# A change to a kernel

A Trainium2 kernel in Tile. Each change is traced through the code before it is run; then its result is given, and at the end why.

## The inputs

From the reference program:

~~~python
kernel_name = 'mk_conv_seq_d2_conv_nchw128_68a323'
~~~

The reference program's inputs, by name, type and shape:

~~~text
x: float32 [4, 128, 128, 128]
L0_conv_ln1_g: float32 [128]
L0_conv_ln1_b: float32 [128]
L0_conv_w_qkv: float32 [128, 384]
L0_conv_w_out: float32 [128, 128]
L0_conv_b_out: float32 [128]
L0_conv_ln2_g: float32 [128]
L0_conv_ln2_b: float32 [128]
L0_conv_w_p0: float32 [128, 256]
L0_conv_b_p0: float32 [256]
L0_conv_dw_k: float32 [256, 1, 5, 5]
L0_conv_bn_g: float32 [256]
L0_conv_bn_b: float32 [256]
L0_conv_w_p2: float32 [256, 128]
L0_conv_b_p2: float32 [128]
L1_conv_w1: float32 [128, 128, 3, 3]
L1_conv_w2: float32 [128, 128, 3, 3]
L1_conv_gamma1: float32 [128]
L1_conv_beta1: float32 [128]
L1_conv_gamma2: float32 [128]
L1_conv_beta2: float32 [128]
~~~

## The kernel

This version passes the check below. Parts that the changes do not touch are left out, as marked.

~~~python
from contextlib import ExitStack
import concourse.bass as bass
import concourse.tile as tile
from concourse import bass_isa, mybir
from concourse.masks import make_identity
from concourse._compat import with_exitstack
F32 = mybir.dt.float32
F8 = mybir.dt.float8e4
AF = mybir.ActivationFunctionType
ALU = mybir.AluOpType
AX = mybir.AxisListType
P = 128
HEADS = 4
HD = P // HEADS
RS = 16
STEP = RS - 2
NR = (P - RS) // STEP + 1
# ... lines 18 to 31 stand in the diff
def layers(
    ctx: ExitStack,
    tc: tile.TileContext,
    safe: bool,
    flag: bass.AP,
    x: bass.AP,
    ln1_g: bass.AP,
    ln1_b: bass.AP,
    w_qkv: bass.AP,
    w_out: bass.AP,
    b_out: bass.AP,
    ln2_g: bass.AP,
    ln2_b: bass.AP,
    w_p0: bass.AP,
    b_p0: bass.AP,
    dw_k: bass.AP,
    bn_g: bass.AP,
    bn_b: bass.AP,
    w_p2: bass.AP,
    b_p2: bass.AP,
    w1: bass.AP,
    w2: bass.AP,
    gamma1: bass.AP,
    beta1: bass.AP,
    gamma2: bass.AP,
    beta2: bass.AP,
    out: bass.AP,
):
    nc = tc.nc
    B = x.shape[0]
    PSUM = bass.MemoryType.PSUM
    tag = "s" if safe else "f"
    const = ctx.enter_context(tc.tile_pool(name=f"const_{tag}", bufs=1))
    dram = ctx.enter_context(
# ... lines 66 to 72 stand in the diff
        t = const.tile([P, n], F32, name=name)
        nc.sync.dma_start(out=t, in_=v.rearrange("(h p) -> p h", p=P))
        return t
    nc.scalar.preload_act_table_set("natural_log_exp_and_others")
    ident = const.tile([P, P], F32, name="ident")
    make_identity(nc, ident)
    avg = const.tile([P, P], F32, name="avg")
    nc.vector.memset(avg, 1.0 / P)
    center = const.tile([P, P], F32, name="center")
    nc.vector.tensor_scalar(center, ident, -1.0 / P, None, ALU.add)
    ones = const.tile([P, HD], F32, name="ones")
    nc.vector.memset(ones, 1.0)
    eps_t = const.tile([P, 1], F32, name="eps_t")
    nc.vector.memset(eps_t, LN_EPS)
    mhalf = const.tile([P, 2], F32, name="mhalf")
    nc.vector.memset(mhalf, -0.5)
    wqkv = const.tile([P, 3 * P], F32, name="wqkv")
    nc.sync.dma_start(out=wqkv, in_=w_qkv)
    g1, b1 = vector(ln1_g, "g1"), vector(ln1_b, "b1")
    wo = const.tile([P, P], F32, name="wo")
    nc.sync.dma_start(out=wo, in_=w_out)
    bo = vector(b_out, "bo")
    g2, b2 = vector(ln2_g, "g2"), vector(ln2_b, "b2")
# ... lines 96 to 103 stand in the diff
    bp2 = vector(b_p2, "bp2")
    ga1, be1 = vector(gamma1, "ga1"), vector(beta1, "be1")
    ga2, be2 = vector(gamma2, "ga2"), vector(beta2, "be2")
    with (
        tc.tile_pool(name=f"prep_{tag}", bufs=1) as prep,
        tc.tile_pool(name=f"ps_p_{tag}", bufs=1, space=PSUM) as ps_p,
    ):
        nc.vector.tensor_scalar(wqkv[:, :P], wqkv[:, :P], float(HD) ** -0.5, None, ALU.mult)
        pb = ps_p.tile([P, 8], F32, name="pb")
        qb = const.tile([P, 1], F32, name="qb")
        nc.tensor.matmul(pb[:, 0:1], wqkv[:, :P], b1, start=True, stop=True)
        nc.vector.tensor_copy(qb, pb[:, 0:1])
        bv = prep.tile([P, 1], F32, name="bv")
        nc.tensor.matmul(pb[:, 1:2], wqkv[:, 2 * P :], b1, start=True, stop=True)
        nc.vector.tensor_copy(bv, pb[:, 1:2])
        nc.tensor.matmul(pb[:, 2:3], wo, bv, start=True, stop=True)
        nc.vector.tensor_tensor(bo, pb[:, 2:3], bo, ALU.add)
        for h in range(2):
            nc.tensor.matmul(pb[:, 3 + h : 4 + h], wp0[:, h, :], b2, start=True, stop=True)
        nc.vector.tensor_tensor(bp0, pb[:, 3:5], bp0, ALU.add)
        nc.vector.tensor_scalar(wqkv, wqkv, g1, None, ALU.mult)
        nc.vector.tensor_scalar(wp0, wp0, g2, None, ALU.mult)
        if not safe:
            sq = prep.tile([P, 2 * P], F32, name="sq")
            nc.vector.tensor_tensor(sq, wqkv[:, : 2 * P], wqkv[:, : 2 * P], ALU.mult)
            all1 = prep.tile([P, P], F32, name="all1")
            nc.vector.memset(all1, 1.0)
            pn = ps_p.tile([P, 2 * P], F32, name="pn")
            nc.tensor.matmul(pn, all1, sq, start=True, stop=True)
            norm = prep.tile([P, 2 * HEADS], F32, name="norm")
            nc.vector.tensor_reduce(
                norm, pn.rearrange("p (h d) -> p h d", d=HD), AX.X, ALU.add
            )
            mask = prep.tile([P, HEADS], F32, name="mask")
            nc.vector.tensor_reduce(
                mask, ident.rearrange("p (h d) -> p h d", d=HD), AX.X, ALU.add
            )
            qb2 = prep.tile([P, 1], F32, name="qb2")
            nc.vector.tensor_tensor(qb2, qb, qb, ALU.mult)
            nc.vector.tensor_scalar(mask, mask, qb2, None, ALU.mult)
            pq = ps_p.tile([P, HEADS], F32, name="pq")
            nc.tensor.matmul(pq, all1, mask, start=True, stop=True)
            bound = prep.tile([P, HEADS], F32, name="bound")
            nc.vector.tensor_scalar(bound, norm[:, :HEADS], float(P), None, ALU.mult)
            nc.vector.tensor_tensor(bound, pq, bound, ALU.add)
            nc.vector.tensor_tensor(bound, bound, norm[:, HEADS:], ALU.mult)
            top = prep.tile([P, 1], F32, name="top")
            nc.vector.tensor_reduce(top, bound, AX.X, ALU.max)
            nc.vector.tensor_scalar(
                flag, top[0:1, :], MAX_SCORE**2 / (2.0 * P), None, ALU.is_ge
            )
    wq, kscale = [], []
    with tc.tile_pool(name=f"wprep_{tag}", bufs=2) as wprep:
        for n, w in enumerate((w1, w2)):
            wf = wprep.tile([P, 9 * P], F32, name="wf")
            nc.sync.dma_start(out=wf, in_=w)
            am = wprep.tile([P, 1], F32, name="am")
            nc.vector.tensor_reduce(am, wf, AX.X, ALU.max, apply_absolute_value=True)
            alpha = wprep.tile([P, 1], F32, name="alpha")
            nc.gpsimd.partition_all_reduce(alpha, am, P, bass_isa.ReduceOp.max)
            nc.vector.tensor_scalar(alpha, alpha, 1e-12, None, ALU.add)
            ks = const.tile([P, 1], F32, name=f"kscale{n}")
            nc.vector.tensor_scalar(ks, alpha, 1.0 / 105.0, None, ALU.mult)
            ra = wprep.tile([P, 1], F32, name="ra")
            nc.vector.reciprocal(ra, alpha)
            nc.vector.tensor_scalar(wf, wf, ra, 1.0, ALU.mult, ALU.min)
            nc.vector.tensor_scalar(wf, wf, -1.0, 7.0, ALU.max, ALU.mult)
            nc.vector.tensor_scalar(wf, wf, ROUND, None, ALU.add)
            q = const.tile([P, 9, P], F8, name=f"wq{n}")
            nc.vector.tensor_scalar(
                q.rearrange("p t o -> p (t o)"), wf, ROUND, None, ALU.subtract, saturate=False
# ... lines 175 to 201 stand in the diff
                pc = ps_m.tile([P, 512], F32, name="pm")
                nc.tensor.matmul(pc[:, :n], center, src(), start=True, stop=True)
                sq = work.tile([P, 512], F32, name="sq")
                nc.scalar.activation(sq[:, :n], pc[:, :n], AF.Square)
                held["pc"], held["sq"] = pc, sq
            def tail():
                pv = ps_m.tile([P, 512], F32, name="pm")
                nc.tensor.matmul(pv[:, :n], avg, held["sq"][:, :n], start=True, stop=True)
                rstd = work.tile([P, 512], F32, name="rstd")
                nc.scalar.activation(rstd[:, :n], pv[:, :n], AF.Ln, bias=eps_t)
                nc.scalar.activation(rstd[:, :n], rstd[:, :n], AF.Exp, scale=-0.5)
                nc.vector.tensor_tensor(dst(), held["pc"][:, :n], rstd[:, :n], ALU.mult)
            return [head, tail]
        def rows_of(t, r, n):
            return t[:, r : r + n, :].rearrange("p r c -> p (r c)")
# ... lines 217 to 227 stand in the diff
                qs[t] = yp.tile([P, RS, P], F32, name="q")
                if i:
                    nc.gpsimd.tensor_copy(rows_of(qs[t], 0, 2), rows_of(qs[t - 1], RS - 2, 2))
                for held, name in ((yr, "yr"), (kr, "kr")):
                    held[t] = yp.tile([P, NR, RS, RS], F32, name=name)
                    if i:
                        nc.gpsimd.tensor_copy(
# ... lines 235 to 247 stand in the diff
                        pm = ps_m.tile([P, 512], F32, name="pm")
                        nc.tensor.matmul(
                            pm[:, : n * P], wqkv[:, m * P : (m + 1) * P], xh[:, : n * P],
                            start=True, stop=True,
                        )
                        if m:
                            nc.scalar.copy(kr[t][:, :, r : r + n, :], windows(pm, n))
                        else:
                            nc.scalar.activation(
                                rows_of(qs[t], r, n), pm[:, : n * P], AF.Identity, bias=qb
                            )
                steps.append(project)
            return steps
        def post_steps(t):
            b, i = bands[t]
            last = i == NR - 1
            rows = RS if last else STEP
            def begin():
                o = ob[t]
                if i:
                    nc.gpsimd.tensor_tensor(o[:, 0:2, :], o[:, 0:2, :], ob[t - 1][:, RS - 2 :, :], ALU.add)
# ... lines 269 to 297 stand in the diff
                    )
                    held["xf"] = xf
                def xn(n=n, held=held):
# ... lines 301 to 366 stand in the diff
            S = {}
            def begin():
                ob[t] = op.tile([P, RS, P], F32, name="ob")
            def queries(j, hs, r=0, n=RS):
                return qs[t][hs, r : r + n, j * STEP : j * STEP + RS]
            def region(src, j):
                return src[t][:, j].rearrange("p r c -> p (r c)")
            def values_in(j):
                pv = ps_m.tile([P, 2, P], F32, name="pm")
                for c in range(2):
                    nc.tensor.matmul(
                        pv[:, c, :], region(yr, j)[:, c * P : (c + 1) * P], wqkv[:, 2 * P :], start=True, stop=True
                    )
                v = attn_t.tile([P, 2, P], F32, name="v")
                nc.scalar.copy(v, pv)
                S["v", j] = v
            def scores(j):
                sc = [ps_s.tile([P, 2, 2, NT], F32, name=f"sc{p}") for p in range(2)]
                for kc in range(2):
                    for h in range(HEADS):
                        hs = slice(h * HD, (h + 1) * HD)
                        nc.tensor.matmul(
                            sc[h // 2][:, h % 2, kc, :].rearrange("p (r c) -> p r c", c=RS),
                            region(kr, j)[hs, kc * P : (kc + 1) * P], queries(j, hs),
                            start=True, stop=True,
                        )
                S["pt", j] = []
                for p in range(2):
                    pt = att.tile([P, 2, 2, NT], F32, name="pt")
                    nc.scalar.activation(pt, sc[p], AF.Exp)
                    S["pt", j].append(pt)
            def scores_safe(j):
                S["pt", j] = [att.tile([P, 2, 2, NT], F32, name="pt") for p in range(2)]
                qt = attn_t.tile([P, NT], F32, name="rd")
                nc.vector.tensor_copy(
                    qt.rearrange("p (r c) -> p r c", c=RS), queries(j, slice(0, P))
                )
                for h in range(HEADS):
                    hs = slice(h * HD, (h + 1) * HD)
                    sc = ps_s.tile([P, 2, 2, NT], F32, name=f"sc{h % 2}")
                    for c in range(2):
                        nc.tensor.matmul(
                            sc[:, 0, c, :],
                            qt[hs, c * P : (c + 1) * P], region(kr, j)[hs],
                            start=True, stop=True,
                        )
                    nmax = small.tile([P, 2], F32, name="nmax")
                    nc.vector.tensor_reduce(nmax, sc[:, 0], AX.X, ALU.max, negate=True)
                    pr = attn_t.tile([P, 2, NT], F32, name="pr")
                    den = small.tile([P, 2], F32, name="den")
                    for c in range(2):
                        nc.scalar.activation(
                            pr[:, c, :], sc[:, 0, c, :], AF.Exp, bias=nmax[:, c : c + 1],
# ... lines 420 to 422 left out
                    for c in range(2):
                        nc.gpsimd.tensor_scalar(
                            pr[:, c, :], pr[:, c, :], den[:, c : c + 1], 1.0, ALU.mult, ALU.mult
                        )
                    for kc in range(2):
                        for c in range(2):
                            nc.tensor.transpose(
                                sc[:, 1, kc, c * P : (c + 1) * P], pr[:, c, kc * P : (kc + 1) * P], ident
                            )
                    nc.scalar.copy(S["pt", j][h // 2][:, h % 2], sc[:, 1])
            def values(j):
                pt, v = S.pop(("pt", j)), S.pop(("v", j))
                po = ps_o.tile([P, 2, NT], F32, name="po")
                for m in range(1 if safe else 2):
                    for kc in range(2):
                        for h in range(HEADS):
                            hs = slice(h * HD, (h + 1) * HD)
                            nc.tensor.matmul(
                                po[hs, m, :], ones if m else v[:, kc, hs], pt[h // 2][:, h % 2, kc, :],
                                start=(kc == 0), stop=(kc == 1),
                            )
                o, po_ = ob[t], po[:, 0, :].rearrange("p (r c) -> p r c", c=RS)
                new = o[:, :, j * STEP + 2 if j else 0 : j * STEP + RS]
                part = attn_t.tile([P, RS, 2], F32, name="part")
                if safe:
                    nc.vector.tensor_copy(new, po_[:, :, 2 if j else 0 :])
                    if j:
                        nc.vector.tensor_copy(part, po_[:, :, 0:2])
                else:
                    rd = attn_t.tile([P, NT], F32, name="rd")
                    nc.vector.reciprocal(rd, po[:, 1, :])
                    rd_ = rd.rearrange("p (r c) -> p r c", c=RS)
                    nc.vector.tensor_tensor(new, po_[:, :, 2 if j else 0 :], rd_[:, :, 2 if j else 0 :], ALU.mult)
                    if j:
                        nc.vector.tensor_tensor(part, po_[:, :, 0:2], rd_[:, :, 0:2], ALU.mult)
                if j:
                    seam = o[:, :, j * STEP : j * STEP + 2]
                    nc.gpsimd.tensor_tensor(seam, seam, part, ALU.add)
            steps = []
            for s in range(NR + 1):
                def one(s=s):
                    if s == 0:
                        begin()
                    if s < NR:
                        (scores_safe if safe else scores)(s)
                def two(s=s):
                    if s < NR:
                        values_in(s)
                    if s:
                        values(s - 1)
                steps += [one, two]
            return steps
        def interleave(main, *others):
            at = [0] * len(others)
            for n, step in enumerate(main):
                step()
                for m, other in enumerate(others):
                    upto = len(other) * (n + 1) // len(main)
                    for s in other[at[m] : upto]:
# ... lines 482 to 504 stand in the diff
        else:
            nc.vector.tensor_scalar(rs, var, ks, None, ALU.mult)
            nc.vector.tensor_scalar(rs, rs, ks, BN_EPS, ALU.mult, ALU.add)
        nc.gpsimd.tensor_tensor(rs, rs, mhalf[:, :n], ALU.pow)
        scale = const.tile([P, n], F32, name=f"scale{name}")
        nc.vector.tensor_tensor(scale, rs, gamma, ALU.mult)
        if ks is not None:
            nc.vector.tensor_scalar(scale, scale, ks, None, ALU.mult)
        shift = const.tile([P, n], F32, name=f"shift{name}")
# ... lines 514 to 520 stand in the diff
        q = pool.tile([P, QW, QW], F8, name=name)
        nc.gpsimd.memset(q[:, 0, :], 0.0)
        nc.gpsimd.memset(q[:, QW - 1, :], 0.0)
        nc.gpsimd.memset(q[:, 1 : QW - 1, 0:1], 0.0)
        nc.gpsimd.memset(q[:, 1 : QW - 1, QW - 1 :], 0.0)
        return q
    def conv3x3(q, w, k):
        pc = ps_c.tile([P, RB, P], F32, name="pc")
        for t in range(9):
            dy, dx = divmod(t, 3)
            nc.tensor.matmul(
                pc, w[:, t, :], q[:, k * RB + dy : k * RB + dy + RB, dx : dx + P],
                start=(t == 0), stop=(t == 8),
            )
        return pc
    def stats_of(st, n, pc):
        nc.vector.bn_stats(st[:, n, :], pc.rearrange("p r c -> p (r c)"))
    blocks = [(b, k) for b in range(B) for k in range(NBLK)]
    q1 = [padded(q1p, f"q1_{b}") for b in range(B)]
    with (
        tc.tile_pool(name="ld", bufs=3) as ld,
        tc.tile_pool(name="bw", bufs=2) as bw,
        tc.tile_pool(name="ps_b", bufs=2, space=PSUM) as ps_b,
    ):
        loaded = {}
        def load(n):
# ... lines 547 to 553 stand in the diff
        def first_stats(n):
            b, k = blocks[n]
            stats_of(st1, n, conv3x3(q1[b], wq[0], k))
        load(0)
        load(1)
        for n, (b, k) in enumerate(blocks):
            if n + 2 < len(blocks):
                load(n + 2)
            cv, xf = loaded.pop(n)
# ... lines 563 to 569 stand in the diff
            for h in range(2):
                nc.tensor.matmul(pb, wp2[:, h, :], ge[:, h, :], start=(h == 0), stop=(h == 1))
            y = ld.tile([P, RB * P], F32, name="y")
            nc.vector.scalar_tensor_tensor(y, pb, bp2, xf, ALU.add, ALU.add)
            nc.sync.dma_start(out=id_d[b][:, k * RB * P : (k + 1) * RB * P], in_=y)
            a = bw.tile([P, RB * P], F32, name="a")
            nc.gpsimd.tensor_scalar(a, y, 1.0, 0.0, ALU.min, ALU.max)
            nc.vector.tensor_scalar(a, a, 15.0, ROUND, ALU.mult, ALU.add)
            nc.vector.tensor_scalar(
                q1[b][:, 1 + k * RB : 1 + (k + 1) * RB, 1 : 1 + P],
                a.rearrange("p (r c) -> p r c", c=P), ROUND, None, ALU.subtract, saturate=False,
            )
            if k:
                first_stats(n - 1)
            if k == NBLK - 1:
                first_stats(n)
    sc1, sh1 = batchnorm([st1], 1, ga1, be1, kscale[0], "1")
    nc.vector.tensor_scalar(sc1, sc1, 15.0, None, ALU.mult)
    nc.vector.tensor_scalar(sh1, sh1, 15.0, None, ALU.mult)
    q2p = ctx.enter_context(tc.tile_pool(name="q2p", bufs=1))
    q2 = [padded(q2p, f"q2_{b}") for b in range(B)]
    ew = ctx.enter_context(tc.tile_pool(name="ew", bufs=3))
    for n, (b, k) in enumerate(blocks):
        pc = conv3x3(q1[b], wq[0], k)
        a = ew.tile([P, RB * P], F32, name="a")
        nc.scalar.activation(a, pc.rearrange("p r c -> p (r c)"), AF.Relu, bias=sh1, scale=sc1)
        nc.vector.tensor_scalar(a, a, 15.0, ROUND, ALU.min, ALU.add)
        nc.vector.tensor_scalar(
            q2[b][:, 1 + k * RB : 1 + (k + 1) * RB, 1 : 1 + P],
            a.rearrange("p (r c) -> p r c", c=P), ROUND, None, ALU.subtract, saturate=False,
        )
        if k:
            stats_of(st2, n - 1, conv3x3(q2[b], wq[1], k - 1))
        if k == NBLK - 1:
            stats_of(st2, n, conv3x3(q2[b], wq[1], k))
    sc2, sh2 = batchnorm([st2], 1, ga2, be2, kscale[1], "2")
    idt = {}
    def load_id(n):
        b, k = blocks[n]
        t = ew.tile([P, RB * P], F32, name="idt")
        nc.sync.dma_start(out=t, in_=id_d[b][:, k * RB * P : (k + 1) * RB * P])
        idt[n] = t
    load_id(0)
    load_id(1)
    for n, (b, k) in enumerate(blocks):
        if n + 2 < len(blocks):
            load_id(n + 2)
        pc = conv3x3(q2[b], wq[1], k)
        z = ew.tile([P, RB * P], F32, name="z")
        nc.scalar.activation(z, pc.rearrange("p r c -> p (r c)"), AF.Identity, bias=sh2, scale=sc2)
        nc.vector.tensor_tensor(z, z, idt.pop(n), ALU.add)
        nc.sync.dma_start(
            out=out[b, :, k * RB : (k + 1) * RB, :].rearrange("c r w -> c (r w)"), in_=z
        )
def conv_seq_kernel(tc: tile.TileContext, *args: bass.AP):
    nc = tc.nc
    with tc.tile_pool(name="flag", bufs=1) as fp:
        flag = fp.tile([1, 1], mybir.dt.int32, name="flag")
        layers(tc, False, flag, *args)
# ... lines 629 to 639 stand in the diff
    "L0_conv_bn_g", "L0_conv_bn_b", "L0_conv_w_p2", "L0_conv_b_p2", "L1_conv_w1", "L1_conv_w2",
    "L1_conv_gamma1", "L1_conv_beta1", "L1_conv_gamma2", "L1_conv_beta2",
]
def kernel(**inputs):
    import numpy as _np
    import concourse.bacc as _bacc
    import concourse.tile as _tile
    from concourse import mybir as _mybir
    from concourse.bass_utils import run_bass_kernel_spmd as _run
    nc = _bacc.Bacc("TRN2", target_bir_lowering=False, num_devices=1)
    arrays, args = {}, []
    for name in _INS:
        a = _np.asarray(inputs[name])
        if name in ("L1_conv_w1", "L1_conv_w2"):
            o, i = a.shape[:2]
            a = a.transpose(1, 2, 3, 0).reshape(i, 9 * o)
        a = _np.ascontiguousarray(a)
        arrays[f"in_{name}_dram"] = a
        args.append(nc.dram_tensor(f"in_{name}_dram", a.shape, _mybir.dt.from_np(a.dtype), kind="ExternalInput").ap())
    args.append(nc.dram_tensor("out_0_dram", tuple(inputs["x"].shape), _mybir.dt.float32, kind="ExternalOutput").ap())
    with _tile.TileContext(nc) as tc:
        conv_seq_kernel(tc, *args)
    r = _run(nc, [arrays], core_ids=[0])
    return r.results[0]["out_0_dram"]
~~~

## The check

Each version is built for the chip and then run in the instruction-level simulator with its race detector on. The run must end, and the outputs must be finite and agree with the reference within bounds. A version can fail by a data race, a semaphore race, a deadlock, NaN or inf, wrong values, a read of memory that it has not written, or a refusal by the build. The simulator fills memory that was never written with NaN and refuses most reads of bytes that still belong to an earlier tile. Tile gives a tile its slot at its first write; tiles of one tag take their slots in the order in which the code first writes them, while other ready work may be reordered; a deadlock over slots is found when the kernel is built.

## Change 1, to the kernel above

~~~diff
--- before.py
+++ after.py
@@ -18,14 +18,17 @@
 NT = RS * RS
 RB = 4
 NBLK = P // RB
-PADW = P + 4
 QW = P + 2
 LN_EPS = 1e-5
 BN_EPS = 1e-5
 ROUND = 12582912.0
 N_TAPS = 25
-PE_TAPS = 6
 MAX_SCORE = 64.0
+NU = 2
+UR = P // NU
+GR = 16
+CW = P // 2 + 2
+NCK = 8
 def row_chunks(start, stop, n=RB):
     return [(r, min(n, stop - r)) for r in range(start, stop, n)]
 @with_exitstack
@@ -66,7 +69,12 @@
         tc.tile_pool(name=f"dram_{tag}", bufs=1, space=bass.MemoryType.DRAM)
     )
     xf_d = [dram.tile([P, P * P], F32, name=f"xf_d{b}") for b in range(B)]
-    cv_d = [dram.tile([P, 2, P * P], F32, name=f"cv_d{b}") for b in range(B)]
+    y2_d = [
+        [dram.tile([UR + 4, 2, 2 * P, CW], F32, name=f"y2_d{b}{u}") for u in range(NU)]
+        for b in range(B)
+    ]
+    cv_d = [dram.tile([P // GR, 2 * P, GR * P], F32, name=f"cv_d{b}") for b in range(B)]
+    dw_d = dram.tile([NCK, P, 16 * 3 * 32], F32, name="dw_d")
     id_d = [dram.tile([P, P * P], F32, name=f"id_d{b}") for b in range(B)]
     def vector(v, name):
         n = v.shape[0] // P
@@ -96,8 +104,6 @@
     wp0 = const.tile([P, 2, P], F32, name="wp0")
     nc.sync.dma_start(out=wp0, in_=w_p0.rearrange("p (h m) -> p h m", h=2))
     bp0 = vector(b_p0, "bp0")
-    dwk = const.tile([P, 2, N_TAPS], F32, name="dwk")
-    nc.sync.dma_start(out=dwk, in_=dw_k.rearrange("(h p) o i j -> p h (o i j)", p=P))
     bng, bnb = vector(bn_g, "bng"), vector(bn_b, "bnb")
     wp2 = const.tile([P, 2, P], F32, name="wp2")
     nc.sync.dma_start(out=wp2, in_=w_p2.rearrange("(h p) m -> p h m", p=P))
@@ -175,27 +181,68 @@
             )
             wq.append(q)
             kscale.append(ks)
+    quad = const.tile([P, HEADS], F32, name="quad")
+    nc.vector.tensor_reduce(quad, ident.rearrange("p (q d) -> p q d", d=32), AX.X, ALU.add)
+    with (
+        tc.tile_pool(name=f"dwp_{tag}", bufs=1) as dwp,
+        tc.tile_pool(name=f"dwm_{tag}", bufs=4) as dwm,
+        tc.tile_pool(name=f"ps_w_{tag}", bufs=4, space=PSUM) as ps_w,
+    ):
+        zero = dwp.tile([P, 2 * 2 * 2 * CW], F32, name="zero")
+        nc.gpsimd.memset(zero, 0.0)
+        for b in range(B):
+            for d in (y2_d[b][0][0:2], y2_d[b][NU - 1][UR + 2 :]):
+                nc.sync.dma_start(
+                    out=d.rearrange("r e c x -> (r e c x)").rearrange("(p n) -> p n", p=P), in_=zero
+                )
+        dwk = dwp.tile([P, 2, N_TAPS], F32, name="dwk")
+        nc.sync.dma_start(out=dwk, in_=dw_k.rearrange("(h p) o i j -> p h (o i j)", p=P))
+        pk = ps_w.tile([P, 2 * P], F32, name="pw")
+        for h in range(2):
+            nc.tensor.transpose(pk[:N_TAPS, h * P : (h + 1) * P], dwk[:, h, :], ident)
+        taps = dwp.tile([N_TAPS, 2 * P], F32, name="taps")
+        nc.vector.tensor_copy(taps, pk[:N_TAPS])
+        pick = dwp.tile([N_TAPS, 35, 7], F32, name="pick")
+        nc.gpsimd.memset(pick, 0.0)
+        for k in range(N_TAPS):
+            dy, dx = divmod(k, 5)
+            nc.vector.tensor_copy(pick[:, dy + 15, dx + 1 : dx + 2], ident[:N_TAPS, k : k + 1])
+        wst = dwp.tile([P, NCK, 16, 3, 32], F32, name="wst")
+        for n in range(3 * 32):
+            s, ro, eo = n // 32, n % 32 // 2, n % 2
+            m = dwm.tile([N_TAPS, 2, 32, 2], F32, name="m")
+            if n < 4:
+                nc.gpsimd.memset(m, 0.0)
+            for half in range(2):
+                nc.vector.tensor_copy(
+                    m[:, half, : GR + 4, :],
+                    pick[:, 15 - ro : 15 - ro + GR + 4, 2 * s - eo + 1 : 2 * s - eo + 3],
+                )
+            pw = ps_w.tile([P, 2 * P], F32, name="pw")
+            nc.tensor.matmul(pw, m.rearrange("t a r e -> t (a r e)"), taps, start=True, stop=True)
+            for half in range(2):
+                hs = slice(64 * half, 64 * half + 64)
+                o = wst[hs, :, :, s, 2 * ro + eo]
+                i_ = pw[hs].rearrange("p (k a c) -> p k a c", k=NCK, a=2)[:, :, half, :]
+                if half:
+                    nc.scalar.copy(o, i_)
+                else:
+                    nc.vector.tensor_copy(o, i_)
+        for k in range(NCK):
+            nc.sync.dma_start(out=dw_d[k], in_=wst[:, k].rearrange("p c s m -> p (c s m)"))
     bands = [(b, i) for b in range(B) for i in range(NR)]
-    n_stat0 = B * sum(len(conv_rows_chunks(i)) for i in range(NR))
-    st0 = const.tile([P, 2, n_stat0, 6], F32, name="st0")
-    st1 = const.tile([P, B * NBLK, 6], F32, name="st1")
-    st2 = const.tile([P, B * NBLK, 6], F32, name="st2")
+    units = [(b, u) for b in range(B) for u in range(NU)]
+    st0 = const.tile([P, NCK, 2, 4, len(units), 6], F32, name="st0")
     with ExitStack() as actx:
         pool = lambda name, bufs, **k: actx.enter_context(
             tc.tile_pool(name=f"{name}_{tag}", bufs=bufs, **k)
         )
-        dgp = pool("dgp", 1)
-        xp, yp, op = pool("xp", 3), pool("yp", 2), pool("op", 2)
-        y2p, accp = pool("y2p", 2), pool("accp", 2)
+        xp, rp, yp, op = pool("xp", 3), pool("rp", 2), pool("yp", 2), pool("op", 2)
+        y2p, up, cp = pool("y2p", 2), pool("up", 2), pool("cp", 2)
         work, att, attn_t = pool("work", 2), pool("att", 2 if safe else 3), pool("attn_t", 2 if safe else 3)
         small = pool("small", 6)
         ps_s, ps_o, ps_m = (pool(n, k, space=PSUM) for n, k in (("ps_s", 1), ("ps_o", 1), ("ps_m", 3)))
-        diag = dgp.tile([P, 2, PE_TAPS, P], F32, name="diag")
-        for h in range(2):
-            for t in range(PE_TAPS):
-                nc.vector.tensor_scalar(diag[:, h, t, :], ident, dwk[:, h, t : t + 1], None, ALU.mult)
-        xb, yr, qs, kr, ob, y2 = {}, {}, {}, {}, {}, {}
-        stat_at = [0]
+        xb, yr, qs, kr, ob = {}, {}, {}, {}, {}
         def normalise(src, n, dst):
             held = {}
             def head():
@@ -217,11 +264,24 @@
         def windows(a, n):
             a = a[:, : n * P]
             return bass.AP(a.tensor, a.offset, [a.ap[0], [STEP, NR], [P, n], [1, RS]])
-        def load_band(t):
+        def load_rows(pool, name, t, r, n):
             b, i = bands[t]
-            xt = xp.tile([P, RS, P], F32, name="xt")
-            nc.sync.dma_start(out=xt, in_=x[b, :, i * STEP : i * STEP + RS, :])
-            xb[t] = xt
+            xt = pool.tile([P, 512], F32, name=name)
+            nc.sync.dma_start(
+                out=xt[:, : n * P].rearrange("p (r c) -> p r c", c=P),
+                in_=x[b, :, i * STEP + r : i * STEP + r + n, :],
+            )
+            return xt
+        def row_blocks(t):
+            return row_chunks(0 if bands[t][1] == 0 else 2, RS)
+        def load_ahead(t, r):
+            blocks = row_blocks(t)
+            at = [r_ for r_, _ in blocks].index(r) + 2
+            if at < len(blocks):
+                xb[t, blocks[at][0]] = load_rows(xp, "xt", t, *blocks[at])
+            elif t + 1 < len(bands):
+                nxt = row_blocks(t + 1)[at - len(blocks)]
+                xb[t + 1, nxt[0]] = load_rows(xp, "xt", t + 1, *nxt)
         def ln1_steps(t):
             b, i = bands[t]
             def begin():
@@ -235,13 +295,14 @@
                             held[t][:, :, 0:2, :], held[t - 1][:, :, RS - 2 :, :]
                         )
             steps = [begin]
-            for r, n in row_chunks(0 if i == 0 else 2, RS):
+            for r, n in row_blocks(t):
                 held = {}
                 def xn(n=n, held=held):
                     held["xn"] = work.tile([P, 512], F32, name="xn")
                     return held["xn"][:, : n * P]
-                steps += normalise(lambda r=r, n=n: rows_of(xb[t], r, n), n * P, xn)
+                steps += normalise(lambda r=r, n=n: xb.pop((t, r))[:, : n * P], n * P, xn)
                 def project(r=r, n=n, held=held):
+                    load_ahead(t, r)
                     xh = held["xn"]
                     nc.gpsimd.tensor_copy(yr[t][:, :, r : r + n, :], windows(xh, n))
                     for m in range(2):
@@ -269,29 +330,16 @@
                     nc.gpsimd.tensor_scalar(o[:, 0:2, :], o[:, 0:2, :], 0.5, 1.0, ALU.mult, ALU.mult)
                 seam = o[:, :rows, STEP : STEP * NR].rearrange("p r (j c) -> p r j c", c=STEP)[:, :, :, 0:2]
                 nc.gpsimd.tensor_scalar(seam, seam, 0.5, 1.0, ALU.mult, ALU.mult)
-                y2[t] = []
-                for h in range(2):
-                    y = y2p.tile([P, RS + 6, PADW], F32, name=f"y2_{h}")
-                    nc.gpsimd.memset(y[:, :, 0:2], 0.0)
-                    nc.gpsimd.memset(y[:, :, PADW - 2 :], 0.0)
-                    if i == 0:
-                        nc.gpsimd.memset(y[:, 2:4, 2 : 2 + P], 0.0)
-                    else:
-                        nc.gpsimd.tensor_copy(
-                            y[:, 0:4, 2 : 2 + P], y2[t - 1][h][:, STEP : STEP + 4, 2 : 2 + P]
-                        )
-                    if last:
-                        nc.gpsimd.memset(y[:, RS + 4 :, 2 : 2 + P], 0.0)
-                    y2[t].append(y)
             steps = [begin]
             for r, n in row_chunks(0, rows):
                 held = {}
                 def project(r=r, n=n, held=held):
                     pm = ps_m.tile([P, 512], F32, name="pm")
                     nc.tensor.matmul(pm[:, : n * P], wo, rows_of(ob[t], r, n), start=True, stop=True)
+                    xr = load_rows(rp, "xr", t, r, n)
                     xf = work.tile([P, 512], F32, name="xf")
                     nc.vector.scalar_tensor_tensor(
-                        xf[:, : n * P], pm[:, : n * P], bo, rows_of(xb[t], r, n), ALU.add, ALU.add
+                        xf[:, : n * P], pm[:, : n * P], bo, xr[:, : n * P], ALU.add, ALU.add
                     )
                     nc.sync.dma_start(
                         out=xf_d[b][:, (i * STEP + r) * P : (i * STEP + r + n) * P], in_=xf[:, : n * P]
@@ -301,66 +349,94 @@
                     held["xn"] = work.tile([P, 512], F32, name="xn")
                     return held["xn"][:, : n * P]
                 def p0(r=r, n=n, held=held):
+                    row = i * STEP + r
                     for h in range(2):
                         pm = ps_m.tile([P, 512], F32, name="pm")
                         nc.tensor.matmul(
                             pm[:, : n * P], wp0[:, h, :], held["xn"][:, : n * P], start=True, stop=True
                         )
+                        y = y2p.tile([P, RB, 2, CW], F32, name=f"y2_{h}")
+                        nc.gpsimd.memset(y[:, :, :, 0:1], 0.0)
+                        nc.gpsimd.memset(y[:, :, :, CW - 1 :], 0.0)
                         nc.scalar.activation(
-                            y2[t][h][:, 4 + r : 4 + r + n, 2 : 2 + P],
-                            pm[:, : n * P].rearrange("p (r c) -> p r c", c=P),
+                            y[:, :n, :, 1 : CW - 1],
+                            pm[:, : n * P].rearrange("p (r c e) -> p r e c", r=n, e=2),
                             AF.Identity, bias=bp0[:, h : h + 1],
                         )
+                        for u in range(NU):
+                            a, z = max(row, u * UR - 2), min(row + n, (u + 1) * UR + 2)
+                            if a < z:
+                                nc.sync.dma_start(
+                                    out=y2_d[b][u][
+                                        a - u * UR + 2 : z - u * UR + 2, :, h * P : (h + 1) * P, :
+                                    ].rearrange("r e p x -> p (r e) x"),
+                                    in_=y[:, a - row : z - row].rearrange("p r e x -> p (r e) x"),
+                                )
                 steps.append(project)
                 steps += normalise(lambda n=n, held=held: held["xf"][:, : n * P], n * P, xn)
                 steps.append(p0)
             return steps
-        def conv_steps(t):
-            b, i = bands[t]
-            r0, r1 = conv_rows(i)
-            off = 2 - STEP * i
-            steps = []
-            def tap(h, k, r, n):
-                dy, dx = divmod(k, 5)
-                return y2[t][h][:, r + off + dy : r + off + dy + n, dx : dx + P]
-            for g, gn in row_chunks(r0, r1, 2 * RB):
-                for h in range(2):
-                    held = {}
-                    chunks = row_chunks(g, g + gn)
-                    def first(h=h, g=g, chunks=chunks, held=held):
-                        held["acc"] = accp.tile([P, 2 * RB, P], F32, name="acc")
-                        for r, n in chunks:
-                            pm = ps_m.tile([P, RB, P], F32, name="pm")
-                            for k in range(PE_TAPS):
+        def conv_steps(n):
+            b, u = units[n]
+            steps, U = [], {}
+            def load(k):
+                ut = up.tile([P, 4, 16, CW], F32, name="u")
+                wt = up.tile([P, 16, 3, 32], F32, name="w")
+                nc.sync.dma_start(out=wt.rearrange("p c s m -> p (c s m)"), in_=dw_d[k])
+                for half in range(2):
+                    ch = 32 * k + 16 * half
+                    for a, z in ((0, GR), (GR, GR + 4)):
+                        nc.sync.dma_start(
+                            out=ut[64 * half + 2 * a : 64 * half + 2 * z].rearrange(
+                                "p g c x -> p g (c x)"
+                            ),
+                            in_=bass.AP(
+                                y2_d[b][u].tensor,
+                                y2_d[b][u][a, 0, ch, 0:1].offset,
+                                [[2 * P * CW, 2 * (z - a)], [GR * 2 * 2 * P * CW, 4], [1, 16 * CW]],
+                            ),
+                        )
+                U[k] = ut, wt
+            def pair(k, jj):
+                ut, wt = U[k]
+                pc = [ps_m.tile([P, 2, 256], F32, name="pm") for _ in range(2)]
+                for j in range(2):
+                    for s in range(3):
+                        for half in range(2):
+                            hs = slice(64 * half, 64 * half + 2 * GR + 8)
+                            for q in range(4):
+                                c = 8 * jj + 4 * j + q
                                 nc.tensor.matmul(
-                                    pm[:, :n, :], diag[:, h, k, :], tap(h, k, r, n),
-                                    start=(k == 0), stop=(k == PE_TAPS - 1),
+                                    pc[half][32 * q : 32 * q + 32, j, :].rearrange(
+                                        "p (g x) -> p g x", g=4
+                                    ),
+                                    wt[hs, c, s, :], ut[hs, :, c, s : s + 64],
+                                    start=(s == 0), stop=(s == 2),
                                 )
-                            nc.vector.scalar_tensor_tensor(
-                                held["acc"][:, r - g : r - g + n, :], tap(h, PE_TAPS, r, n),
-                                dwk[:, h, PE_TAPS : PE_TAPS + 1], pm[:, :n, :], ALU.mult, ALU.add,
-                            )
-                    def more(k, h=h, g=g, gn=gn, held=held):
-                        a = held["acc"][:, :gn, :]
-                        nc.vector.scalar_tensor_tensor(
-                            a, tap(h, k, g, gn), dwk[:, h, k : k + 1], a, ALU.mult, ALU.add
-                        )
-                    def finish(h=h, g=g, gn=gn, chunks=chunks, held=held):
-                        a = held["acc"]
-                        for n_, (r, n) in enumerate(chunks):
-                            nc.vector.bn_stats(
-                                st0[:, h, stat_at[0] + n_, :], rows_of(a, r - g, n)
-                            )
+                for half in range(2):
+                    cv = cp.tile([P, 2, 4, 64], F32, name=f"c{half}")
+                    nc.scalar.copy(cv.rearrange("p j g x -> p (j g x)"), pc[half].rearrange("p j n -> p (j n)"))
+                    for j in range(2):
+                        nc.vector.bn_stats(
+                            st0[:, k, half, 2 * jj + j, n, :], cv[:, j].rearrange("p g x -> p (g x)")
+                        )
+                        ch = 32 * k + 16 * half + 8 * jj + 4 * j
                         nc.sync.dma_start(
-                            out=cv_d[b][:, h, g * P : (g + gn) * P], in_=rows_of(a, 0, gn)
-                        )
-                        if h:
-                            stat_at[0] += len(chunks)
-                    steps.append(first)
-                    rest = list(range(PE_TAPS + 1, N_TAPS))
-                    for a in range(0, len(rest), 2):
-                        steps.append(lambda ks=rest[a : a + 2], more=more: [more(k) for k in ks])
-                    steps.append(finish)
+                            out=bass.AP(
+                                cv_d[b].tensor,
+                                cv_d[b][4 * u, ch, 0:1].offset,
+                                [[64, P], [2 * P * GR * P, 4], [1, 64]],
+                            ),
+                            in_=cv[:, j],
+                        )
+            for k in range(NCK):
+                def one(k=k):
+                    if k == 0:
+                        load(0)
+                    if k + 1 < NCK:
+                        load(k + 1)
+                    pair(k, 0)
+                steps += [one, lambda k=k: pair(k, 1)]
             return steps
         def attention(t):
             b, i = bands[t]
@@ -482,23 +558,35 @@
                         s()
                     at[m] = upto
         T = len(bands)
-        load_band(0)
+        todo, done = [], 0
+        for n_, blk in enumerate(row_blocks(0)[:2]):
+            xb[0, blk[0]] = load_rows(xp, "xt", 0, *blk)
         for s in ln1_steps(0):
             s()
         for t in range(T):
-            if t + 1 < T:
-                load_band(t + 1)
             side = post_steps(t - 1) if t >= 1 else []
             side += ln1_steps(t + 1) if t + 1 < T else []
-            interleave(attention(t), side, conv_steps(t - 2) if t >= 2 else [])
-        interleave(post_steps(T - 1), conv_steps(T - 2))
-        for s in conv_steps(T - 1):
+            conv = []
+            if t >= 2:
+                b, i = bands[t - 2]
+                if i == 4:
+                    todo += conv_steps(2 * b)
+                    share = -(-len(todo) // 4)
+                elif i == NR - 1:
+                    todo += conv_steps(2 * b + 1)
+                    share = -(-len(todo) // 5)
+                if todo:
+                    conv, todo = todo[:share], todo[share:]
+            interleave(attention(t), side, conv)
+        interleave(post_steps(T - 1), todo)
+        for s in conv_steps(len(units) - 1):
             s()
     def batchnorm(stats, n, gamma, beta, ks, name):
         mv = const.tile([P, n, 2], F32, name=f"mv{name}")
         for h in range(n):
             nc.vector.bn_aggr(mv[:, h, :], stats[h].rearrange("p c s -> p (c s)"))
-        mean, var = mv[:, :, 0], mv[:, :, 1]
+        return affine(mv[:, :, 0], mv[:, :, 1], n, gamma, beta, ks, name)
+    def affine(mean, var, n, gamma, beta, ks, name):
         rs = const.tile([P, n], F32, name=f"rs{name}")
         if ks is None:
             nc.vector.tensor_scalar(rs, var, BN_EPS, None, ALU.add)
@@ -514,7 +602,39 @@
         nc.vector.tensor_tensor(shift, mean, scale, ALU.mult)
         nc.vector.tensor_tensor(shift, beta, shift, ALU.subtract)
         return scale, shift
-    sc0, sh0 = batchnorm([st0[:, h] for h in range(2)], 2, bng, bnb, None, "0")
+    mv0 = const.tile([P, 2, 2], F32, name="mv0")
+    with (
+        tc.tile_pool(name=f"bn0_{tag}", bufs=1) as bn0,
+        tc.tile_pool(name=f"ps_q_{tag}", bufs=1, space=PSUM) as ps_q,
+    ):
+        nk = NCK * 2 * 4
+        mv = bn0.tile([P, 2, nk], F32, name="mvp")
+        flat = st0.rearrange("p k a j n s -> p (k a j) (n s)")
+        for k in range(nk):
+            nc.vector.bn_aggr(mv[:, :, k], flat[:, k, :])
+        sq = bn0.tile([P, nk], F32, name="sqp")
+        nc.vector.tensor_tensor(sq, mv[:, 0, :], mv[:, 0, :], ALU.mult)
+        nc.vector.tensor_tensor(mv[:, 1, :], mv[:, 1, :], sq, ALU.add)
+        all1 = bn0.tile([P, 1], F32, name="all1")
+        nc.vector.memset(all1, 1.0 / 32)
+        pq = ps_q.tile([P, 2, 2], F32, name="pq")
+        for m in range(2):
+            ex = bn0.tile([P, nk, 4], F32, name=f"ex{m}")
+            for q in range(4):
+                nc.vector.tensor_scalar(ex[:, :, q], mv[:, m, :], quad[:, q : q + 1], None, ALU.mult)
+            for h in range(2):
+                nc.tensor.matmul(
+                    pq[:, m, h : h + 1],
+                    ex.rearrange("p k q -> p (k q)")[:, h * P : (h + 1) * P], all1,
+                    start=True, stop=True,
+                )
+        nc.vector.tensor_copy(mv0, pq)
+        sq0 = bn0.tile([P, 2], F32, name="sq0")
+        nc.vector.tensor_tensor(sq0, mv0[:, 0, :], mv0[:, 0, :], ALU.mult)
+        nc.vector.tensor_tensor(mv0[:, 1, :], mv0[:, 1, :], sq0, ALU.subtract)
+    sc0, sh0 = affine(mv0[:, 0, :], mv0[:, 1, :], 2, bng, bnb, None, "0")
+    st1 = const.tile([P, B * NBLK, 6], F32, name="st1")
+    st2 = const.tile([P, B * NBLK, 6], F32, name="st2")
     q1p = ctx.enter_context(tc.tile_pool(name="q1p", bufs=1))
     ps_c = ctx.enter_context(tc.tile_pool(name="ps_c", bufs=4, space=PSUM))
     def padded(pool, name):
@@ -547,7 +667,12 @@
             b, k = blocks[n]
             px = slice(k * RB * P, (k + 1) * RB * P)
             cv = ld.tile([P, 2, RB * P], F32, name="cv")
-            nc.sync.dma_start(out=cv, in_=cv_d[b][:, :, px])
+            nc.sync.dma_start(
+                out=cv,
+                in_=cv_d[b][k // 4].rearrange("(h p) n -> p h n", p=P)[
+                    :, :, k % 4 * RB * P : (k % 4 + 1) * RB * P
+                ],
+            )
             xf = ld.tile([P, RB * P], F32, name="xfl")
             nc.sync.dma_start(out=xf, in_=xf_d[b][:, px])
             loaded[n] = cv, xf
@@ -563,7 +688,9 @@
             ge = bw.tile([P, 2, RB * P], F32, name="ge")
             for h in range(2):
                 nc.scalar.activation(
-                    ge[:, h, :], cv[:, h, :], AF.Gelu, bias=sh0[:, h : h + 1], scale=sc0[:, h : h + 1]
+                    ge[:, h, :].rearrange("p (r c e) -> p r e c", r=RB, e=2),
+                    cv[:, h, :].rearrange("p (r e c) -> p r e c", r=RB, e=2),
+                    AF.Gelu, bias=sh0[:, h : h + 1], scale=sc0[:, h : h + 1],
                 )
             nc.scalar.activation(ge, ge, AF.Gelu)
             pb = ps_b.tile([P, RB * P], F32, name="pb")
@@ -629,11 +756,6 @@
         large = nc.values_load(flag[0:1, 0:1])
         with tc.If(large > 0):
             layers(tc, True, flag, *args)
-def conv_rows(i):
-    return (0 if i == 0 else STEP * i - 2), (P if i == NR - 1 else STEP * (i + 1) - 2)
-def conv_rows_chunks(i):
-    r0, r1 = conv_rows(i)
-    return [c for g, gn in row_chunks(r0, r1, 2 * RB) for c in row_chunks(g, g + gn)]
 _INS = [
     "x", "L0_conv_ln1_g", "L0_conv_ln1_b", "L0_conv_w_qkv", "L0_conv_w_out", "L0_conv_b_out",
     "L0_conv_ln2_g", "L0_conv_ln2_b", "L0_conv_w_p0", "L0_conv_b_p0", "L0_conv_dw_k",
~~~

### Trace

1. The diff, hunk by hunk.
 - Constants: PADW and PE_TAPS go; NU=2, UR=64, GR=16, CW=66, NCK=8 arrive.
 - DRAM: `y2_d` of [68,2,256,66] per (b,u), `cv_d` reshaped to [8,256,2048], `dw_d` added.
 - `dwk` leaves `const`; a preparation block builds `zero`, `taps`, `pick`, `m`, `wst` with pools `dwp`, `dwm` (4 buffers), `ps_w` (4).
 - `st0` changes shape; `diag` goes.
 - `load_band` becomes `load_rows`/`load_ahead` on tag "xt", and "xr" is a second load.
 - `post_steps` writes `y` tiles to DRAM; `conv_steps` becomes matmuls over `u`, `w`, `pm`, `c0`, `c1`.
 - The driver schedules by unit; `batchnorm` is split into `affine`; statistics 0 are combined by matmul; `cv` loads and Gelu views change; `conv_rows` goes.

2. Zero borders. `y2_d[b][0][0:2]` holds 2*2*256*66 = 67584 elements, which is 528 per partition; `zero` has 2*2*2*66 = 528. The last slice `[UR + 2 :]` is also two rows. The sizes match.

3. `pick`. It is [25,35,7], wholly cleared, then one element per tap at (dy+15, dx+1). The copy reads rows 15-ro to 35-ro, so 0..20 at ro=15 and 15..35 at ro=0. Columns start at 2s-eo+1, from 0 (s=0, eo=1) to 5 (s=2, eo=0), ending at 7. In bounds.

4. `m`, over its trips. `m = dwm.tile([N_TAPS, 2, 32, 2], F32, name="m")` is requested 96 times under one tag with four slots. Trip 0: `if n < 4: nc.gpsimd.memset(m, 0.0)` writes all 32 rows of both halves, then each half's copy rewrites `m[:, half, : GR + 4, :]`, rows 0..19. The matmul reads `m.rearrange("t a r e -> t (a r e)")`, all 128 columns. Trips 1 to 3 do the same on the other three slots.

5. Trip 4: does anything write rows 20..31 of the new tile? The memset is skipped. The two copies write 20*2 floats per half, so columns 0..39 and 64..103. Columns 40..63 and 104..127 have no writer under this tile. Its slot is that of an earlier `m`, and those bytes still carry that tile's memset zeros. The matmul takes the whole 128 columns as stationary operand, so it reads 48 columns per partition that belong to an earlier tile. The numbers would be zero on the chip, but the check refuses a read of bytes still held by an earlier tile. The same occurs on trips 5 to 95.

6. Could the read be narrower than it looks? The operand is `m.rearrange(...)` with no slice, and `pw` is then read through `pw[hs]` with 64 partitions each, so all 128 output partitions are wanted. Nothing in the loop closes this. The block is unconditional, run first with `safe=False`.

7. `wst` and `dw_d`. Each n writes column 2*ro+eo of shift s for both halves, 96 columns in all, so the whole tile is filled before the eight DMAs. `pk[:N_TAPS]` is written by two transposes in columns 0..255 before `taps` copies it.

8. x loads. Band 0 has blocks 0,4,8,12; later bands have 2,6,10 and a short 14 (n=2). `load_ahead` at position 0 loads position 2; at position 2 it loads position 0 of the next band. Two tiles are outstanding against three slots, and `xb.pop((t, r))` finds each key once, in `head`.

9. `y` to DRAM. Both edge columns are cleared, the interior is written for n rows, and only rows below n are stored. Image row 62 goes to unit 0 at index 64 and to unit 1 at index 0; rows 64 and 65 reach indices 66 and 67 of unit 0. All 68 rows of each unit get a writer.

10. Is unit 0 read before band 4 wrote row 65? Band 4 covers 56..69. `post_steps(4)` runs at t=5, and `conv_steps(2 * b)` is queued when bands[t-2] is 4, at t=6. Unit 1 waits for i=8, one t after its post steps; the last unit runs after `post_steps(T - 1)`. The orders hold.

11. Conv matmuls. `ut` holds partitions 0..39 and 64..103; the operand `hs` is exactly 40 partitions from 0 or 64, all loaded. Row tiles 0 and 64 write separate `pm` tiles, one 2 KiB bank each. The PSUM page of the Trainium skill says a `first_mm` matmul clears bits for the bank in the quadrants written: for j=1 it clears finished j=0 sums' bits only, so no data is lost.

12. Strides. In `cv_d`, 64*p with p=32q+2ro+eo gives q*2048 plus row and parity; the group step 256*2048 matches. `ex` columns order k, half, j, q into 256 channels, cut into two 128-column stationaries. Both agree.

13. Forecast: the first certain fault is at n=4 of the weight preparation, a matmul over columns of `m` that only an earlier tile of the slot wrote. It does not depend on the schedule. The expected refusal is a stale read; the conv addressing, the unit order and the PSUM banks show no competing fault.

Verdict before the run: it reads memory that it has not written, or goes out of bounds (chance of passing: 8 in 100).

### Result

The version read memory that it had not written, or went out of bounds.

~~~text
RuntimeError: Attempt to read data for sbuf tensor m_304 (id: 61) accessed memory that's potentially conflicting with
  - m_272 (line 213, id: 57)
~~~

## Trying a fix

Step 5 found it: `m_304` (id 61) is the tile of trip 4, and `m_272` (id 57), four ids earlier, is the tile of trip 0 whose slot it took. Each new `m` must clear its own padding, so the memset has to run on every trip.

~~~diff
--- before.py
+++ after.py
@@ -212,6 +212,5 @@
             s, ro, eo = n // 32, n % 32 // 2, n % 2
             m = dwm.tile([N_TAPS, 2, 32, 2], F32, name="m")
-            if n < 4:
-                nc.gpsimd.memset(m, 0.0)
+            nc.gpsimd.memset(m, 0.0)
             for half in range(2):
                 nc.vector.tensor_copy(
~~~

Every trip now writes all 128 columns of its own `m` before the matmul, so no byte is left to an earlier tile. The 92 added memsets take no new space, and Tile orders each before the two copies and after the slot's former matmul. The remaining risk is a later fault in the convolution or statistics, which the early stop never reached; their addressing and slot counts recount cleanly, so passing is likely. Chance of passing: 77 in 100.

The patched version passed the check.

The pass confirms that the uncleared bytes of `m` were the refused read, and that no later fault shows in the simulator; the patched version was not run on a chip. The patch cures the fault. It gives up the change's clearing of only four tiles: each later trip's copies now also wait for a memset of the whole tile. Clearing only `m[:, :, GR + 4 :, :]` there is another place to mend.

## Why change 1 failed

The deciding rule is the check's: a tile requested again under its tag is a new tile, and its predecessor's zeros do not carry over. Before the change `diag` had one buffer, and its loop wrote every slice that a matmul read.

Only the checker objects. By `lhsT.T @ rhs`, a stationary column reaches only its own output partition. Stale columns could fill `pw`, `wst`, `dw_d` and `wt` partitions 40..63 and 104..127, while the convolution reads `wt[hs, c, s, :]` with `hs = slice(64 * half, 64 * half + 2 * GR + 8)`.

The trace in hindsight. The forecast was right, and step 5 decided it. Step 6 errs in "all 128 output partitions are wanted": all 128 are copied into `wst`, but the convolution reads 40 per half, 80 in all, so the unwritten columns never reach an output. Step 5's "The numbers would be zero on the chip" rests on the four tiles rotating through four slots, which the id gap of four makes likely but no printed line states. The failing run did not reach the unit order and convolution strides of steps 10 to 12; the patched version ran through them and agreed with the reference.

To carry over. When a loop clears a rotating tile on only some of its trips, compare what each other trip writes with the full range its readers take; bytes meant to persist need a tile allocated once outside the loop, or a write on every trip.
